# A change to a kernel

A Trainium2 kernel in raw Bass. Each change is traced through the code before it is run; then its result is given, and at the end why.

## The inputs

From the reference program:

~~~python
kernel_name = 'mk_flamingo_gated_d2_seqx_r8_3fdc34'
~~~

The reference program's inputs, by name, type and shape:

~~~text
x: float32 [4, 256, 256]
itok_BxS_13_99985: int32 [4, 256]
ctx_2048: float32 [4, 256, 256]
mask_BxSxS2_ff0: float32 [4, 256, 256]
g_xattn: float32 [2]
g_ffn: float32 [2]
L0_ffn_w_gate: float32 [1024, 256]
L0_ffn_w_up: float32 [1024, 256]
L0_ffn_w_down: float32 [256, 1024]
L1_xattn_wq: float32 [256, 256]
L1_xattn_bq: float32 [256]
L1_xattn_wk: float32 [256, 256]
L1_xattn_bk: float32 [256]
L1_xattn_wv: float32 [256, 256]
L1_xattn_bv: float32 [256]
L1_xattn_wo: float32 [256, 256]
L1_xattn_bo: float32 [256]
L1_ffn_positions: int32 [2, 128]
L1_ffn_ln1_w: float32 [256]
L1_ffn_ln2_w: float32 [256]
L1_ffn_q_w: float32 [3072, 256]
L1_ffn_kv_w: float32 [4160, 256]
L1_ffn_o_w: float32 [256, 2048]
L1_ffn_gate_w: float32 [16, 256]
L1_ffn_w1: float32 [16, 352, 256]
L1_ffn_w2: float32 [16, 256, 176]
L1_ffn_sh_gu_w: float32 [704, 256]
L1_ffn_sh_down_w: float32 [256, 352]
~~~

## The kernel

This version passes the check below. Parts that the changes do not touch are left out, as marked.

~~~python
import concourse.bass as bass
from concourse import mybir
from contextlib import ExitStack
P = 128
B, S, D = 4, 256, 256
T = B * S // P
TB = S // P
C = D // P
E0 = 4
VOCAB = 12500
F0 = 1024
FC = F0 // P
# ... lines 13 to 15 left out
NH, HD, QHD = 16, 128, 192
E1, TOPK, I1 = 16, 4, 176
SHI = 2 * I1
ROUTED = E1 * I1 // P
CH = -(-(E1 * I1 + SHI) // P)
LAST = E1 * I1 + SHI - (CH - 1) * P
WCH = 4 * P + D
MAGIC = 12582912.0
NEG = -3.0e38
SCALE = float(QHD) ** -0.5
XSCALE, WSCALE, QSCALE, HSCALE = 2.0 ** 6, 2.0 ** 8, 2.0 ** 6, 2.0 ** 2
# ... lines 27 to 29 left out
def flamingo(nc, x, itok, ctxT, mask, gates, w_gate, w_up, w_down, wq, wkT, wvT, wo, bq, bkc, bv, bo,
# ... lines 31 to 34 left out
    with ctx:
# ... lines 36 to 39 left out
        xs = sb("xs", [P, T, D])
        ctxT_sb = sb("ctxT_sb", [P, C, B * S])
        hid = sb("hid", [P, T, D])
        armK = sb("armK", [P, 16384])
        armR = sb("armR", [P, 20992])
        armW = sb("armW", [P, 3072])
        xw8 = sb("xw8", [P, 4 * C * D // 2])
# ... lines 47 to 61 left out
        wTb = armK[0:3 * E1, 15744:15744 + T * P // 2].bitcast(bf16)
        xT2 = armK[:, 12288:14336].bitcast(fp16).rearrange("p (k c n) -> p k c n", k=2, c=C)
        scores = armR[:, 0:8192].rearrange("p (r h s) -> p r h s", r=2, h=XH)
        vaug = armR[:, 8192:8192 + T * XH * XA].rearrange("p (t h a) -> p t h a", t=T, h=XH)
        probT = armR[:, 16896:20992].rearrange("p (h l n) -> p h l n", h=XH, l=TB)
        wraw = armR[:, 0:6144].rearrange("p (k n) -> p k n", k=3)
        xw = armR[:, 18944:20992].rearrange("p (k c n) -> p k c n", k=4, c=C)
        vals = armR[:, 0:8192].rearrange("p (r l n) -> p r l n", r=2, l=TB)
        attnT = armR[:, 8192:12288].bitcast(fp16).rearrange("p (h k n) -> p h k n", h=NH, k=2)
        x2buf = armW[:, 2560:3072].rearrange("p (u n) -> p u n", u=TB)
        EARLY, FIRST = 6, 11
        SB = (4, 7)
        LOADS = ((0, EARLY), (EARLY, FIRST), (FIRST, 14), (14, 19), (19, CH))
# ... lines 75 to 98 stand in the diff
        qk = armW[:, 0:1024].bitcast(fp16).rearrange("p (r k n) -> p r k n", r=2, k=2)
        probD = armW[:, 1024:1792].rearrange("p (r n) -> p r n", r=2)
# ... lines 101 to 110 left out
        hbuf = sb("hbuf", [P, 3, D])
# ... lines 112 to 126 left out
        JOB = {}
        def ask(*keys):
            for key in keys:
                JOB[key] = len(JOB)
        ask(("A", 0), ("A", 1))
        for i in range(T + 2):
            if i >= 2:
                ask(("C", i - 2))
            if i < T:
                ask(("B", i))
            if i + 2 < T:
                ask(("A", i + 2))
        for b in range(B + 1):
# ... lines 140 to 146 stand in the diff
        powin, rstd, nhalf = sb("powin", [P, JOBS]), sb("rstd", [P, JOBS]), sb("nhalf", [P, 1])
        wsum, wsc, thr = sb("wsum", [P, 3]), sb("wsc", [P, 3]), sb("thr", [P, 6])
# ... lines 149 to 154 left out
        lg = sb("lg", [P, 2, 8, E1])
        lw = sb("lw", [P, 2, 3 * E1], bf16)
        wqo = hid[:, 0:4, :].rearrange("p (k c) n -> p k c n", k=2)
        diag = hid[:, 4:6, :].rearrange("p a (i n) -> p (a i) n", i=2)
# ... lines 159 to 166 left out
        vec_step, pow_in, pow_out = sem("vec_step"), sem("pow_in"), sem("pow_out")
# ... lines 168 to 172 left out
        a_h, a_hTp, a_hTs, a_z, a_zsel, a_th, a_gu, a_guTp, a_guTs, a_y, a_x1 = (
            sem("a_" + n) for n in "h hTp hTs z zsel th gu guTp guTs y x1".split())
        b_xq, b_xqTp, b_xqTs, b_gu, b_th, b_p, b_q, b_qTp, b_qTs, b_d, b_x2 = (
            sem("b_" + n) for n in "xq xqTp xqTs gu th p q qTp qTs d x2".split())
        (c_xq, c_xqTp, c_xqTs, c_qp, c_q, c_qTp, c_qTs, c_s, c_sm, c_nm, c_p, c_pTp, c_pTs, c_pv, c_pvs, c_oT, c_o,
         c_oqTp, c_oqTs, c_op, c_x3) = (
            sem("c_" + n) for n in "xq xqTp xqTs qp q qTp qTs s sm nm p pTp pTs pv pvs oT o oqTp oqTs op x3".split())
        (d_h, d_xn, d_vo, d_vofree, d_qkp, d_qs, d_s, d_sm, d_nm, d_e, d_p, d_pTp, d_pTs, d_a, d_as) = (
            sem("d_" + n) for n in "h xn vo vofree qkp qs s sm nm e p pTp pTs a as".split())
        (e_x2, e_x2Tp, e_x2Ts, e_lg, e_lgs, e_ex, e_w, e_wTp, e_wTs, e_gu, e_wb, e_th, e_gud, e_act, e_dn, e_acc, e_yT,
         e_yt, e_out, e_prod, e_hi) = (
            sem("e_" + n) for n in "x2 x2Tp x2Ts lg lgs ex w wTp wTs gu wb th gud act dn acc yT yt out prod hi".split())
        w_hi, w_lo, d_xT2, d_qh, d_ah, trib_ready = (sem(n) for n in "w_hi w_lo d_xT2 d_qh d_ah trib_ready".split())
        NV = TB * (NH * HD // 512)
        VO = {}
        def vo_step(i):
# ... lines 189 to 201 stand in the diff
            order = [key for i in range(STEPS) for key in vo_step(i)] + LATE
            for n, key in enumerate(order):
# ... lines 204 to 210 stand in the diff
        XT2 = {key[:2]: 1 + n for n, key in enumerate([key for key in VO_ORDER if key[0] in "TX"])}
        def weights_bank(n):
            return 4 + n % 2 if n > LATE_END else 4
        def vo_bank(key):
            return 5 if key in LATE else 6 + VO[key] % 2
# ... lines 216 to 218 left out
        def misc_plan():
            uses = [("Th", 0)]
            for i in range(FRONT):
# ... lines 222 to 228 left out
        FRONT = T + 5
        MISC_USES = misc_plan()
# ... lines 231 to 234 left out
        def _(sp):
            sp.dma_start(xs[:, 0:2, :], x[:, 0:2, :]).then_inc(ld["x0"], 16)
# ... lines 237 to 241 left out
            sp.dma_start(xs[:, 2:T, :], x[:, 2:T, :]).then_inc(ld["x1"], 16)
# ... lines 243 to 248 left out
            sp.wait_ge(c_s, T * (T - TB))
            sp.dma_start(armK[:, 0:4096], kwT).then_inc(ld["kw"], 16)
            sp.wait_ge(c_s, T * T)
            sp.dma_start(armK[:, 4096:8192], qwT).then_inc(ld["qw"], 16)
            sp.wait_ge(c_pv, XG * T)
            sp.dma_start(armR[:, 16896:20992], vwT).then_inc(ld["vw"], 16)
            sp.wait_ge(c_x3, T)
            sp.dma_start(armK[:, 9216:12288], owT[:, 0:3 * PIECE]).then_inc(ld["ow"], 16)
            sp.dma_start(sel, sel_d).then_inc(ld["sel"], 16)
            for k, (lo, hi) in enumerate(LOADS):
                if k == 1:
                    sp.wait_ge(w_lo, SPLIT["v", PIECES - 1] + 1)
                    sp.dma_start(raw_piece("o", PIECES - 1), owT[:, 3 * PIECE:4 * PIECE]).then_inc(ld["ow_last"], 16)
                    sp.wait_ge(w_lo, SPLIT["o", PIECES - 1] + 1)
                    sp.wait_ge(d_vo, VO["V", B - 1, NV - 1] + 1)
                if k == 2:
                    sp.wait_ge(d_vo, VO["O", B - 1, TB - 1] + 1)
                sp.dma_start(armR[:, place[lo]:place[lo] + WCH * (hi - lo)],
                             w_moe[:, WCH * lo:WCH * hi]).then_inc(ld_moe[k], 16)
            for t in range(T):
                sp.wait_ge(e_out, t + 1)
                sp.dma_start(out[:, t, :], xs[:, t, :]).then_inc(st_out, 16)
            sp.wait_ge(st_out, 16 * T)
        @block.gpsimd
        def _(pool):
# ... lines 274 to 278 left out
            for k in range(JOBS):
                pool.wait_ge(pow_in, k + 1)
                nc.gpsimd.tensor_tensor(rstd[:, k:k + 1], powin[:, k:k + 1], nhalf[:, :], ALU.pow).then_inc(pow_out, 1)
# ... lines 282 to 287 left out
                if k in keys_at:
# ... lines 289 to 292 left out
                    if b >= 2:
                        pool.wait_ge(c_s, T * TB * (b - 1))
# ... lines 295 to 298 left out
        def _(dve):
# ... lines 300 to 305 left out
            def step(ins):
                run(ins)
                settle()
            V = nc.vector
            def ln_stats(job, src, eps):
                job = JOB[job]
                step(V.bn_stats(st[:, :], src))
                step(V.bn_aggr(mv[:, job, :], st[:, :]))
                V.tensor_scalar(powin[:, job:job + 1], mv[:, job, 1:2], eps, None, ALU.add).then_inc(pow_in, 1)
            def ln_norm(job, src, dst):
                job = JOB[job]
                dve.wait_ge(pow_out, job + 1)
                return V.tensor_scalar(dst, src, mv[:, job, 0:1], rstd[:, job:job + 1], ALU.subtract, ALU.mult)
# ... lines 319 to 335 left out
            ln_norm(("A", 0), xs[:, 0, :], hbuf[:, 0, :]).then_inc(a_h, 1)
            def values(t):
                if t == 0:
                    dve.wait_ge(vaug_zero, 1 + XG)
                    dve.wait_ge(ld["biases"], 48)
                dve.wait_ge(vproj, t + 1)
                for j in range(XG):
                    o = vaug[:, t, :, :].rearrange("p (g j) a -> p g j a", j=XG)[:, :, j, XD * j:XD * j + XD]
                    i0 = bank[6 + t % 2][:, 0:D].rearrange("p (g j d) -> p g j d", j=XG, d=XD)[:, :, j, :]
                    i1 = bvb[:, :].rearrange("p (g j d) -> p g j d", j=XG, d=XD)[:, :, j, :]
                    V.tensor_tensor(o, i0, i1, ALU.add).then_inc(v_ready, 1)
# ... lines 347 to 360 left out
            def ternary_scales():
                dve.wait_ge(wsum_ready, 1)
                step(V.tensor_scalar(wsc[:, :], bank[5][:, 0:3], 1.0 / (F0 * D), 1e-5, ALU.mult, ALU.add))
                run(V.tensor_scalar(thr[:, 0:3], wsc[:, :], 0.5, None, ALU.mult))
                run(V.tensor_scalar(thr[:, 3:6], wsc[:, :], -0.5, None, ALU.mult))
                settle()
            def ternary(k):
                dst = (gub[:, 0, :, :], gub[:, 1, :, :], dnb[:, :, :])[k].rearrange("p c n -> p (c n)")
                step(V.tensor_scalar(dst, wraw[:, k, :], thr[:, 3 + k:4 + k], None, ALU.is_lt))
                V.scalar_tensor_tensor(dst, wraw[:, k, :], thr[:, k:k + 1], dst, ALU.is_gt,
                                       ALU.subtract).then_inc(ternary_ready, 1)
# ... lines 372 to 376 left out
            def a_norm(t):
                if t >= 1:
                    dve.wait_ge(a_hTp, t)
                ln_norm(("A", t), xs[:, t, :], hbuf[:, 0, :]).then_inc(a_h, 1)
# ... lines 381 to 406 left out
            def b_front(t):
# ... lines 408 to 414 left out
                if t >= 1:
                    dve.wait_ge(b_xqTp, t)
# ... lines 417 to 436 left out
            def b_back(t):
                dve.wait_ge(b_d, t + 1)
                V.scalar_tensor_tensor(xs[:, t, :], bank[misc_bank("Dn", t)][:, 0:D], cb[:, t, 0:1], xs[:, t, :],
                                       ALU.mult, ALU.add).then_inc(b_x2, 1)
# ... lines 441 to 451 left out
            def c_query(t):
# ... lines 453 to 457 left out
                V.tensor_tensor(h, h, bqb[:, :], ALU.add).then_inc(c_q, 1)
            def c_scores(t, k):
# ... lines 460 to 464 left out
                for i in range(2):
                    h = 2 * k + i
                    V.tensor_tensor_reduce(
                        out=scores[:, t % 2, h, :], in0=bank[SB[k % 2]][:, S * i:S * i + S], in1=maskt[:, t % 2, :],
                        scale=1.0, scalar=NEG, op0=ALU.add, op1=ALU.max,
                        accum_out=mxC[:, t % 2, h:h + 1]).then_inc(c_sm, 1)
# ... lines 471 to 485 left out
            def c_back(t):
                dve.wait_ge(c_op, t + 1)
                step(V.scalar_tensor_tensor(obuf, bank[misc_bank("op", t)][:, 0:D], cc[:, t, 5:6],
                                            swb[:, 2:4, :].rearrange("p a n -> p (a n)"), ALU.mult, ALU.mult))
# ... lines 490 to 513 stand in the diff
                p = vo_bank(key)
                t = TB * b + u
                if kind != "W":
                    dve.wait_ge(d_vo, n + 1)
                if kind in "TX":
                    if n == 0:
                        dve.wait_ge(ld["ln"], 32)
                    w = ln1_sb if kind == "T" else ln2_sb
                    run(V.tensor_scalar(ctxT_sb[:, 0, P * t:P * t + P], bank[p][:, 0:P], w[:, 0:1], None, ALU.mult))
                    V.tensor_scalar(ctxT_sb[:, 1, P * t:P * t + P], bank[p][:, P:2 * P], w[:, 1:2], None,
                                    ALU.mult).then_inc(d_vofree, 1)
                    dve.wait_ge(d_vofree, n + 1)
                    full, hi, lo = (a[:, :, P * t:P * t + P] for a in (ctxT_sb, xT2[:, 0], xT2[:, 1]))
# ... lines 527 to 533 stand in the diff
                    V.scalar_tensor_tensor(hid[:, t, :], bank[p][:, 0:D], 1 / (QSCALE * WSCALE), hid[:, t, :],
                                           ALU.mult, ALU.add).then_inc(d_vofree, 1)
                    dve.wait_ge(d_vofree, n + 1)
                elif kind == "G":
                    L = lg[:, u, :, :]
                    step(V.tensor_reduce(L[:, 0, 8:9], bank[p][:, 0:E1], AX.X, ALU.max, negate=True))
                    V.tensor_scalar(L[:, 1, :], bank[p][:, 0:E1], L[:, 0, 8:9], None, ALU.add).then_inc(d_vofree, 1)
                else:
                    dve.wait_ge(e_w, t + 1)
                    dve.wait_ge(ld["sel"], 16)
                    dve.wait_ge(d_vo, n + 1)
                    V.tensor_copy(wTb[:, P * t:P * t + P], halfs(p)[0:3 * E1, 0:P]).then_inc(d_vofree, 1)
            def split_lo(kind, n):
                w = split_piece(kind, n)
                dve.wait_ge(w_hi, SPLIT[kind, n] + 1)
                V.scalar_tensor_tensor(w[:, 1, :], raw_piece(kind, n), WSCALE, w[:, 0, :], ALU.mult,
                                       ALU.subtract).then_inc(w_lo, 1)
            int8_weights()
            for i in range(FRONT):
# ... lines 553 to 565 left out
                if i in (1, 2):
                    values(T // 2 * (i - 1) + 1)
                if o:
                    c_out(i - 5)
                if i == FRONT - 1:
                    for u in range(TB):
                        vo_read(("T", 0, u))
                if s:
                    c_scores(i - 3, 2)
                if i in (1, 2):
                    values(T // 2 * (i - 1) + 2)
                if m:
                    b_back(i - 2)
# ... lines 579 to 588 stand in the diff
                    values(T // 2 * (i - 1) + 3)
                if o:
                    c_back(i - 5)
                if g:
# ... lines 593 to 598 stand in the diff
                    c_scores(i - 3, 5)
                if a:
                    b_front(i)
# ... lines 602 to 609 stand in the diff
                if i == 1:
                    ternary(2)
# ... lines 612 to 627 stand in the diff
                run(V.tensor_reduce(mxD[:, r, 0:1], bank[2 + r][:, 0:P], AX.X, ALU.max))
                step(V.tensor_reduce(mxD[:, r, 1:2], bank[2 + r][:, P:3 * P], AX.X, ALU.max))
# ... lines 630 to 640 left out
                                       qk[:, g % 2, 0, :], ALU.mult, ALU.subtract).then_inc(d_qs, 1)
            def d_attn_lo(g):
# ... lines 643 to 654 stand in the diff
                r = t % 2
                L = lg[:, r, :, :]
                mx8, pr, keep, w, r1, r2 = (L[:, i, :] for i in range(6))
                dve.wait_ge(e_ex, t + 1)
                step(V.tensor_reduce(mx8[:, 9:10], pr, AX.X, ALU.add))
                step(V.reciprocal(mx8[:, 10:11], mx8[:, 9:10]))
                step(V.tensor_scalar(pr, pr, mx8[:, 10:11], None, ALU.mult))
                step(V.max(mx8[:, 0:8], pr))
# ... lines 663 to 668 stand in the diff
                step(V.tensor_scalar(w, w, mx8[:, 10:11], None, ALU.mult))
                if t >= 2:
                    dve.wait_ge(d_vo, VO["W", t // TB - 1, r] + 1)
                step(V.tensor_copy(lw[:, r, 0:E1], w))
                step(V.tensor_tensor(r1, w, lw[:, r, 0:E1], ALU.subtract))
                step(V.tensor_copy(lw[:, r, E1:2 * E1], r1))
                step(V.tensor_tensor(r2, r1, lw[:, r, E1:2 * E1], ALU.subtract))
                V.tensor_copy(lw[:, r, 2 * E1:3 * E1], r2).then_inc(e_w, 1)
            dve.wait_ge(ld["tri"], 16)
            V.tensor_copy(trib[:, :], tri[:, :]).then_inc(trib_ready, 1)
            G = B * NH
            for i in range(STEPS):
                b, h = divmod(i, NH)
                if 4 <= i < G + 4:
# ... lines 683 to 691 stand in the diff
                if 1 <= i <= G:
# ... lines 693 to 711 stand in the diff
                half, c = divmod(n, CH)
                r, rows = n % 2, P if c < CH - 1 else LAST
                g = thE[0:rows, r, :]
                dve.wait_ge(e_th, n + 1)
                step(V.scalar_tensor_tensor(g, g, 1.0, bank[2 * r][0:rows, :], ALU.add, ALU.mult))
# ... lines 717 to 723 left out
                                           ALU.mult).then_inc(e_gud, 1)
                if FIRST <= n + AHEAD < CH:
# ... lines 726 to 740 stand in the diff
            for t in range(T):
                dve.wait_ge(e_yt, t + 1)
                step(V.scalar_tensor_tensor(hid[:, t, :], bank[t % 2][:, 0:D], YSCALE, hid[:, t, :], ALU.mult, ALU.add))
                V.scalar_tensor_tensor(xs[:, t, :], hid[:, t, :], tg[:, 3:4], xs[:, t, :], ALU.mult,
                                       ALU.add).then_inc(e_out, 1)
        @block.scalar
        def _(act):
            A = nc.scalar
            for dst, src, n in ((ident[:, :], ident_d, "consts"), (headmask[:, :], headmask_d, "consts"),
                                (gcol[:, :], gates, "gates"), (bk_sb[:, :], bkc, "cols"), (tok_i[:, :], itok, "tok"),
                                (hid[:, 0:2, :], wq, "wqo"), (hid[:, 2:4, :], wo, "wqo"),
# ... lines 752 to 759 left out
            def a_hT(t):
                act.wait_ge(a_hTp, t + 1)
# ... lines 762 to 764 left out
            def a_tanh(t):
# ... lines 766 to 768 left out
                A.activation(ubuf, zbuf, ACT.Tanh, scale=0.5).then_inc(a_th, 1)
# ... lines 770 to 774 left out
            def b_xT(t):
                act.wait_ge(b_xqTp, t + 1)
# ... lines 777 to 779 left out
            def b_tanh(t, j):
# ... lines 781 to 785 left out
                A.activation(thB[:, j, :], bank[0][:, :], ACT.Tanh, scale=cb[:, t, 3:4]).then_inc(b_th, 1)
# ... lines 787 to 817 left out
            def c_oqT(t):
                act.wait_ge(c_oqTp, t + 1)
                if t >= 1:
                    act.wait_ge(c_op, t)
# ... lines 822 to 829 left out
            def magnitudes():
                act.wait_ge(ld["raw"], 48)
                for k in range(3):
                    if k:
                        act.wait_ge(wabs_ready, k)
                    A.activation(armR[:, 6144:8192], wraw[:, k, :], ACT.Abs,
                                 accum_out=wsum[:, k:k + 1]).then_inc(wabs_ready, 1)
            def split_hi(kind, n):
                for k, (lo, hi) in enumerate(LOADS):
                    if (kind, n) == ("moe", lo):
                        act.wait_ge(ld_moe[k], 16)
                if kind in "kqv" and n == 0:
                    act.wait_ge(ld[kind + "w"], 16)
                if kind == "o":
# ... lines 844 to 849 stand in the diff
                    act.wait_ge(w_lo, SPLIT[kind, n])
                A.activation(split_piece(kind, n)[:, 0, :], raw_piece(kind, n), ACT.Copy,
                             scale=WSCALE).then_inc(w_hi, 1)
            a_hT(0)
            keys()
            for i in range(FRONT):
# ... lines 856 to 886 left out
                    c_xT(i - 2)
                if g:
# ... lines 889 to 894 stand in the diff
                if m:
                    c_qT(i - 2)
# ... lines 897 to 900 left out
                if r:
                    c_pT(i - 4, 7)
# ... lines 903 to 914 stand in the diff
                    A.activation(lg[:, u, 1, :], lg[:, u, 1, :], ACT.Exp).then_inc(e_ex, 1)
            G = B * NH
            act.wait_ge(ternary_ready, 3)
            for i in range(STEPS):
                b, h = divmod(i, NH)
                if 4 <= i < G + 4:
                    g = i - 4
                    act.wait_ge(d_a, g + 1)
# ... lines 923 to 929 stand in the diff
                    if i >= 2:
                        act.wait_ge(d_s, i - 1)
# ... lines 932 to 939 stand in the diff
                    if g >= 2:
                        act.wait_ge(d_a, g - 1)
                    copy(probDT[:, g % 2, :], bank[4][:, 0:3 * P], d_pTs)
                if 1 <= i < G + 1:
# ... lines 944 to 947 left out
                        act.wait_ge(d_pTp, g - 1)
                    A.activation(probD[:, r, 0:P], bank[2 + r][:, 0:P], ACT.Exp, bias=nmD[:, r, 0:1],
# ... lines 950 to 959 stand in the diff
                act.wait_ge(e_gu, n + 1)
                if n >= 2:
                    act.wait_ge(e_act, n - 1)
                A.activation(thE[0:rows, r, :], bank[2 * r][0:rows, :], ACT.Tanh,
# ... lines 964 to 970 stand in the diff
                else:
# ... lines 972 to 975 left out
                if c == CH - 1:
# ... lines 977 to 980 left out
        def _(pe):
# ... lines 982 to 993 left out
            def values(t):
                if t < 2:
                    pe.wait_ge(kraw_ready, 3 + t)
                else:
                    pe.wait_ge(v_ready, XG * (t - 1))
                for i in range(C):
                    last = M(bank[6 + t % 2][:, 0:D], ctxT_sb[:, i, P * t:P * t + P], xw[:, 2, i, :],
                             start=i == 0, stop=i == C - 1)
                last.then_inc(vproj, 1)
            PARTS = ((0, 0), (0, 1), (1, 0))
            def misc(kind, t):
                n = MISC[kind, t]
                if n >= 2:
                    before, tile = MISC_USES[n - 2]
                    pe.wait_ge(READER[before], tile + 1)
# ... lines 1009 to 1087 left out
            def c_score(t, k):
                c, pair = divmod(k, 4)
                n = T * t + k
                if k == 0:
                    pe.wait_ge(c_qTs, t + 1)
                    pe.wait_ge(keysm_ready, C * (t // TB + 1))
# ... lines 1094 to 1128 left out
            def c_outp(t):
# ... lines 1130 to 1133 left out
                last.then_inc(c_op, 1)
            def vo_make(key):
                kind, b, u = key
                n = VO[key]
                p = vo_bank(key)
                if key in LATE:
                    pe.wait_ge(d_vofree, n)
                elif n >= 2:
                    pe.wait_ge(d_vofree, n - 1)
                elif n:
                    pe.wait_ge(c_sm, XH * T)
                else:
                    pe.wait_ge(c_pvs, T)
                t = TB * b + u
                if kind in "TX":
                    pe.wait_ge(d_xn if kind == "T" else e_x2, t + 1)
                    h = hbuf[:, u, :] if kind == "T" else x2buf[:, u, :]
                    for c in range(C):
                        last = Tr(bank[p][:, P * c:P * c + P], h[:, P * c:P * c + P], ident[:, :])
                elif kind == "G":
                    pe.wait_ge(d_vofree, VO["X", b, u] + 1)
                    pe.wait_ge(ld["gw"], 16)
                    for i in range(C):
                        last = M(bank[p][:, 0:E1], ctxT_sb[:, i, P * t:P * t + P], gw[:, i, :], start=i == 0,
                                 stop=i == C - 1)
                elif kind == "W":
# ... lines 1160 to 1166 stand in the diff
                    for i in range(C):
                        for m, (x_, w_) in enumerate(PARTS):
                            last = M(bank[p][:, :], xT2[:, x_, i, P * t:P * t + P], w[:, w_, 512 * i:512 * i + 512],
                                     start=i == 0 and m == 0, stop=i == C - 1 and m == 2)
                else:
                    pe.wait_ge(w_lo, SPLIT["o", PIECES - 1] + 1)
                    pe.wait_ge(d_as, NH * (b + 1))
                    for h in range(NH):
                        q, at = divmod(h, NH // PIECES)
                        for m, (x_, w_) in enumerate(PARTS):
                            last = M(bank[p][:, 0:D], attnT[:, h, x_, P * u:P * u + P],
                                     split_piece("o", q)[:, w_, D * at:D * at + D],
                                     start=h == 0 and m == 0, stop=h == NH - 1 and m == 2)
                last.then_inc(d_vo, 1)
            def d_qk(g):
                b, h = divmod(g, NH)
                pe.wait_ge(d_xT2, XT2["T", b])
                if g >= 2:
                    pe.wait_ge(d_qs, g - 1)
# ... lines 1186 to 1192 stand in the diff
                        for m, (w_, x_) in enumerate(PARTS):
                            last = M(bank[g % 2][:, S * k:S * k + S],
                                     split_piece(kind, q)[:, w_, 512 * i + HD * at:512 * i + HD * at + HD],
# ... lines 1196 to 1201 left out
            for i in range(FRONT):
# ... lines 1203 to 1231 left out
                if i == 0:
# ... lines 1233 to 1236 left out
                    for k in range(2):
                        for c in range(C):
                            for n in range(C):
                                at = 512 * k + D * n + P * c
# ... lines 1241 to 1276 left out
            def d_score(g):
# ... lines 1278 to 1284 left out
                for m, (q, k) in enumerate(PARTS):
                    M(s[:, 0:P], v[:, q, 0:P], v[:, k, S:S + P], start=m == 0, stop=False)
                M(s[:, 0:P], identb[:, :], trib[:, :], start=False, stop=True)
                for m, (q, k) in enumerate(PARTS):
# ... lines 1289 to 1295 left out
                    last = Tr(bank[4][:, P * i:P * i + P], probD[:, g % 2, P * i:P * i + P], ident[:, :])
                last.then_inc(d_pTp, 1)
# ... lines 1298 to 1304 stand in the diff
                M(bank[5][:, P:S], vals[:, b % 2, 1, HD * h:HD * h + HD], probDT[:, g % 2, S:3 * P],
                  start=False, stop=True).then_inc(d_a, 1)
# ... lines 1307 to 1313 stand in the diff
                if 1 <= i < G:
                    d_qk(i)
                if 1 <= i <= G:
                    d_score(i - 1)
                if 2 <= i <= G + 1:
# ... lines 1319 to 1325 stand in the diff
            def e_down(n):
                half, c = divmod(n, CH)
                r, rows = n % 2, P if c < CH - 1 else LAST
                pe.wait_ge(e_act, n + 1)
                if n == 0:
                    pe.wait_ge(d_vofree, VO["O", B - 1, TB - 1] + 1)
                if c == 0 and half == 1:
                    pe.wait_ge(e_yT, C)
                w = split_piece("moe", c)[0:rows, :, 4 * P:WCH]
                for k in range(C):
                    for m, (a, b) in enumerate(PARTS):
                        last = M(bank[6 + k][:, :], w[:, a, P * k:P * k + P], actE[0:rows, r, b, :],
                                 start=c == 0 and m == 0, stop=c == CH - 1 and m == 2)
                last.then_inc(e_dn, 1)
            for n in range(2 * CH):
                half, c = divmod(n, CH)
                r, rows = n % 2, P if c < CH - 1 else LAST
                if half == 0:
                    pe.wait_ge(w_lo, SPLIT["moe", n] + 1)
                if n == LATE_END + 1:
                    pe.wait_ge(d_vofree, VO_END)
# ... lines 1347 to 1350 left out
                for k in range(2):
                    for i in range(C):
                        at = 2 * P * k + P * i
                        for m, (a, b) in enumerate(PARTS):
                            last = M(bank[2 * r + k][0:rows, :], split_piece("moe", c)[:, a, at:at + rows],
# ... lines 1356 to 1358 left out
                if c < ROUTED:
                    if 1 <= n <= LATE_END + 1:
                        pe.wait_ge(e_prod, n)
                    elif n >= 2:
                        pe.wait_ge(e_act, n - 1)
                    M(bank[weights_bank(n)][:, :], sel[:, P * c:P * c + P], wTb[:, 512 * half:512 * half + 512],
# ... lines 1365 to 1371 stand in the diff
            for t in range(T):
                if t < 4:
                    pe.wait_ge(e_yT, C)
                else:
# ... lines 1376 to 1381 left out
def kernel(**inputs):
# ... lines 1383 to 1407 left out
    moe = np.zeros((P, CH, WCH), np.float32)
# ... lines 1409 to 1450 left out
~~~

## The check

Each version is built for the chip and then run in the instruction-level simulator with its race detector on. The run must end, and the outputs must be finite and agree with the reference within bounds. A version can fail by a data race, a semaphore race, a deadlock, NaN or inf, wrong values, a read of memory that it has not written, or a refusal by the build. The simulator fills memory that was never written with NaN and refuses most reads of bytes that still belong to an earlier tile.

## Change 1, to the kernel above

~~~diff
--- before.py
+++ after.py
@@ -75,24 +75,28 @@
         place = [12288 + WCH * c for c in range(FIRST)] + [WCH * c for c in range(CH - FIRST)]
         PIECE = 4 * D
         PIECES = 4096 // PIECE
-        SPLITS = {}
+        PLACES = {}
         for n in range(PIECES):
-            SPLITS["k", n] = (armK, PIECE * n), (armK, PIECE * (n - 1) if n else 8192)
-        for n in range(PIECES):
-            SPLITS["q", n] = (armK, 4096 + PIECE * n), (armK, 4096 + PIECE * (n - 1))
-        for n in range(PIECES):
-            SPLITS["v", n] = (armR, 16896 + PIECE * n), (armR, 16896 + PIECE * (n - 1)) if n else (armK, 7168)
-        for n in range(PIECES):
-            SPLITS["o", n] = ((armK, 9216 + PIECE * n) if n < 3 else (armR, 19968),
-                              (armK, 9216 + PIECE * (n - 1)) if n else (xw8, 0))
+            PLACES["k", n] = (armK, PIECE * n), (armK, PIECE * (n - 1) if n else 8192)
+            PLACES["q", n] = (armK, 4096 + PIECE * n), (armK, 4096 + PIECE * (n - 1))
+            PLACES["v", n] = (armR, 16896 + PIECE * n), (armR, 16896 + PIECE * (n - 1)) if n else (xw8, 0)
+            PLACES["o", n] = ((armK, 9216 + PIECE * n) if n < 3 else (armR, 19968),
+                              (armK, 9216 + PIECE * (n - 1) if n else 7168))
         for n in range(CH):
-            SPLITS["moe", n] = (armR, place[n]), (armR, place[n - 1]) if n else (armK, 7168)
-        SPLIT = {key: n for n, key in enumerate(SPLITS)}
+            PLACES["moe", n] = (armR, place[n]), (armR, place[n - 1]) if n else (xw8, 0)
+        ORDER = ([("k", n) for n in range(PIECES)] + [("q", 0)] + [("v", n) for n in range(PIECES)]
+                 + [("q", n) for n in range(1, PIECES)] + [("o", n) for n in range(PIECES)]
+                 + [("moe", n) for n in range(CH)])
+        SPLIT_AT = {1: ("v", 2), 2: ("v", 3), 3: ("q", 1), 5: ("q", 2), 7: ("q", 3), 8: ("o", 0), 9: ("o", 1),
+                    10: ("o", 2), 11: ("o", 3)}
+        for n in range(FIRST):
+            SPLIT_AT[(B - 1) * NH + 1 + n] = ("moe", n)
+        SPLIT = {key: n for n, key in enumerate(ORDER)}
         def raw_piece(kind, n):
-            (arm, at), size = SPLITS[kind, n][0], WCH if kind == "moe" else PIECE
+            (arm, at), size = PLACES[kind, n][0], WCH if kind == "moe" else PIECE
             return arm[:, at:at + size]
         def split_piece(kind, n):
-            (arm, at), size = SPLITS[kind, n][1], WCH if kind == "moe" else PIECE
+            (arm, at), size = PLACES[kind, n][1], WCH if kind == "moe" else PIECE
             return arm[:, at:at + size].bitcast(fp16).rearrange("p (k n) -> p k n", k=2)
         gub = armW[:, 0:2048].bitcast(bf16).rearrange("p (k c n) -> p k c n", k=2, c=C)
         dnb = armW[:, 2048:3072].bitcast(bf16).rearrange("p (c n) -> p c n", c=FC)
@@ -140,7 +144,7 @@
             if b >= 2:
                 ask(*(("E", TB * (b - 2) + u) for u in range(TB)))
             if b < B:
-                ask(*((k, TB * b + u) for u in range(TB) for k in "DR"))
+                ask(*((k, TB * b + u) for k in "DR" for u in range(TB)))
         ask(*(("E", TB * (B - 1) + u) for u in range(TB)))
         JOBS = len(JOB)
         st, mv = sb("st", [P, 6]), sb("mv", [P, JOBS, 2])
@@ -189,13 +193,15 @@
             b, h = divmod(i, NH)
             todo = []
             if i == 0:
-                todo += [("T", 0, u) for u in range(TB)] + [("V", 0, u) for u in range(NV)]
+                todo += [("T", 0, u) for u in range(TB)]
+            if i < NV // 2:
+                todo += [("V", 0, u) for u in range(2 * i, 2 * i + 2)]
             if b + 1 < B and h == 11:
                 todo += [("T", b + 1, u) for u in range(TB)]
             if b + 1 < B and h >= 12:
                 todo += [("V", b + 1, u) for u in range(2 * (h - 12), 2 * (h - 12) + 2)]
-            if b >= 1 and h in (3, 7, 8, 13):
-                kind = {3: "O", 7: "X", 8: "G", 13: "W"}[h]
+            if b >= 1 and h in (3, 6, 7, 13):
+                kind = {3: "O", 6: "X", 7: "G", 13: "W"}[h]
                 todo += [(kind, b - 1, u) for u in range(TB)]
             return todo
         def vo_plan():
@@ -204,7 +210,7 @@
                 VO[key] = n
             return order
         STEPS = B * NH + 4
-        LATE_END = 8
+        LATE_END = 12
         LATE = [(kind, B - 1, u) for kind in "XGW" for u in range(TB)]
         VO_ORDER = vo_plan()
         VO_END = len(VO_ORDER)
@@ -490,24 +496,24 @@
                 step(V.tensor_tensor(obuf, obuf, bob[:, :], ALU.add))
                 V.scalar_tensor_tensor(xs[:, t, :], obuf, tg[:, 1:2], xs[:, t, :], ALU.mult,
                                        ALU.add).then_inc(c_x3, 1)
-            def d_norm(t):
-                if True:
-                    j = JOB["D", t]
-                    ln_stats(("D", t), xs[:, t, :], 1e-5)
-                    step(ln_norm(("D", t), xs[:, t, :], hid[:, t, :]))
-                    if t < 2:
-                        dve.wait_ge(a_hTp, T)
-                        dve.wait_ge(b_xqTp, T)
-                    else:
-                        dve.wait_ge(d_vo, VO["T", (t - 2) // 2, t % 2] + 1)
-                    step(V.tensor_tensor_reduce(out=hbuf[:, t % 2, :], in0=hid[:, t, :], in1=hid[:, t, :],
-                                                scale=1.0 / D, scalar=0.0, op0=ALU.mult, op1=ALU.add,
-                                                accum_out=mv[:, j + 1, 1:2]))
-                    V.tensor_scalar(powin[:, j + 1:j + 2], mv[:, j + 1, 1:2], 1e-6, None,
-                                    ALU.add).then_inc(pow_in, 1)
-                    dve.wait_ge(pow_out, j + 2)
-                    V.tensor_scalar(hbuf[:, t % 2, :], hid[:, t, :], rstd[:, j + 1:j + 2], None,
-                                    ALU.mult).then_inc(d_xn, 1)
+            def d_stats(t):
+                ln_stats(("D", t), xs[:, t, :], 1e-5)
+            def d_square(t):
+                j = JOB["R", t]
+                if t < TB:
+                    dve.wait_ge(a_hTp, T)
+                    dve.wait_ge(b_xqTp, T)
+                else:
+                    dve.wait_ge(d_vo, VO["T", t // TB - 1, t % TB] + 1)
+                step(ln_norm(("D", t), xs[:, t, :], hid[:, t, :]))
+                step(V.tensor_tensor_reduce(out=hbuf[:, t % TB, :], in0=hid[:, t, :], in1=hid[:, t, :],
+                                            scale=1.0 / D, scalar=0.0, op0=ALU.mult, op1=ALU.add,
+                                            accum_out=mv[:, j, 1:2]))
+                V.tensor_scalar(powin[:, j:j + 1], mv[:, j, 1:2], 1e-6, None, ALU.add).then_inc(pow_in, 1)
+            def d_scale(t):
+                j = JOB["R", t]
+                dve.wait_ge(pow_out, j + 1)
+                V.tensor_scalar(hbuf[:, t % TB, :], hid[:, t, :], rstd[:, j:j + 1], None, ALU.mult).then_inc(d_xn, 1)
             def vo_read(key):
                 kind, b, u = key
                 n = VO[key]
@@ -527,7 +533,7 @@
                     step(V.tensor_scalar(hi, full, XSCALE, None, ALU.mult))
                     V.scalar_tensor_tensor(lo, full, XSCALE, hi, ALU.mult, ALU.subtract).then_inc(d_xT2, 1)
                 elif kind == "V":
-                    l, q = divmod(u, NV // TB)
+                    q, l = divmod(u, TB)
                     V.tensor_scalar(vals[:, b % 2, l, 512 * q:512 * q + 512], bank[p][:, :], 1 / (XSCALE * WSCALE),
                                     None, ALU.mult).then_inc(d_vofree, 1)
                 elif kind == "O":
@@ -579,10 +585,12 @@
                     c_front(i - 2)
                 if i + 1 < T:
                     a_norm(i + 1)
+                if i == 0:
+                    ternary_scales()
+                    ternary(0)
+                    ternary(1)
                 if a:
                     x1(i)
-                if i == 0:
-                    ternary_scales()
                 if s:
                     c_scores(i - 3, 3)
                 if i in (1, 2):
@@ -593,6 +601,8 @@
                     b_hidden(i - 1, 1)
                 if s:
                     c_scores(i - 3, 4)
+                if i in (FRONT - 4, FRONT - 3):
+                    split_lo("k", 2 * (i - FRONT + 4))
                 if m:
                     c_query(i - 2)
                 if s:
@@ -602,8 +612,6 @@
                 if s:
                     c_scores(i - 3, 6)
                 if i == 0:
-                    ternary(0)
-                    ternary(1)
                     dve.wait_ge(ld["x1"], 16)
                 if g:
                     b_quant(i - 1)
@@ -612,16 +620,16 @@
                     int8_scales()
                 if s:
                     c_scores(i - 3, 7)
+                if i in (FRONT - 4, FRONT - 3):
+                    split_lo("k", 2 * (i - FRONT + 4) + 1)
                 if i + 2 < T:
                     ln_stats(("A", i + 2), xs[:, i + 2, :], 1e-5)
                 if i == FRONT - 3:
-                    for u in range(TB):
-                        d_norm(u)
-                    for n in range(PIECES):
-                        split_lo("k", n)
+                    for stage in (d_stats, d_square, d_scale):
+                        for u in range(TB):
+                            stage(u)
                 if i == FRONT - 1:
-                    for n in range(PIECES):
-                        split_lo("q", n)
+                    split_lo("q", 0)
             def d_softmax(g):
                 r = g % 2
                 dve.wait_ge(d_s, g + 1)
@@ -643,12 +651,15 @@
                 dve.wait_ge(d_ah, g + 1)
                 V.scalar_tensor_tensor(attnT[:, g % NH, 1, :], bank[5][:, 0:S], QSCALE, attnT[:, g % NH, 0, :],
                                        ALU.mult, ALU.subtract).then_inc(d_as, 1)
-            def e_norm(t):
+            def e_square(t):
                 j = JOB["E", t]
-                dve.wait_ge(d_vo, VO["X", t // TB - 1, t % TB] + 1 if t >= TB else 1)
+                if t >= TB:
+                    dve.wait_ge(d_vo, VO["X", t // TB - 1, t % TB] + 1)
                 step(V.tensor_tensor_reduce(out=x2buf[:, t % TB, :], in0=hid[:, t, :], in1=hid[:, t, :], scale=1.0 / D,
                                             scalar=0.0, op0=ALU.mult, op1=ALU.add, accum_out=mv[:, j, 1:2]))
                 V.tensor_scalar(powin[:, j:j + 1], mv[:, j, 1:2], 1e-6, None, ALU.add).then_inc(pow_in, 1)
+            def e_scale(t):
+                j = JOB["E", t]
                 dve.wait_ge(pow_out, j + 1)
                 V.tensor_scalar(x2buf[:, t % TB, :], hid[:, t, :], rstd[:, j:j + 1], None, ALU.mult).then_inc(e_x2, 1)
             def e_route(t):
@@ -663,6 +674,10 @@
                 step(V.memset(mx8[:, TOPK:8], 2.0))
                 step(V.match_replace(out=keep, in_to_replace=mx8[:, 0:8], in_values=pr, imm_value=-1.0))
                 step(V.tensor_scalar(keep, keep, 0.0, None, ALU.is_lt))
+            def e_weights(t):
+                r = t % 2
+                L = lg[:, r, :, :]
+                mx8, pr, keep, w, r1, r2 = (L[:, i, :] for i in range(6))
                 step(V.tensor_tensor(w, keep, pr, ALU.mult))
                 step(V.tensor_reduce(mx8[:, 9:10], w, AX.X, ALU.add))
                 step(V.reciprocal(mx8[:, 10:11], mx8[:, 9:10]))
@@ -683,9 +698,9 @@
                     d_attn_lo(i - 4)
                 if i == 0:
                     d_qk_lo(0)
-                    for n in range(PIECES):
-                        split_lo("v", n)
-                if h != 3:
+                    split_lo("v", 0)
+                    split_lo("v", 1)
+                if i == 3 or h != 3:
                     for key in vo_step(i):
                         if key[:2] != ("T", 0):
                             vo_read(key)
@@ -693,19 +708,19 @@
                     d_softmax(i - 1)
                 if 1 <= i < G:
                     d_qk_lo(i)
-                if i in (2, 3, 5, 6):
-                    split_lo("o", (2, 3, 5, 6).index(i))
-                if h in (5, 6) and b >= 1:
-                    e_norm(TB * (b - 1) + h - 5)
-                if h in (8, 9) and b + 1 < B:
-                    d_norm(TB * (b + 1) + h - 8)
-                if h in (10, 11) and b >= 1:
-                    e_route(TB * (b - 1) + h - 10)
                 if 1 <= i <= G:
                     d_normalise(i - 1)
-                if 0 <= i - G + NH < FIRST:
-                    split_lo("moe", i - G + NH)
-                if h == 3:
+                if i in SPLIT_AT:
+                    split_lo(*SPLIT_AT[i])
+                for u in range(TB):
+                    before, after = TB * (b - 1) + u, TB * (b + 1) + u
+                    if b >= 1 and h in (4, 5):
+                        (e_square, e_scale)[h - 4](before)
+                    if b + 1 < B and h in (5, 6, 7):
+                        (d_stats, d_square, d_scale)[h - 5](after)
+                    if b >= 1 and h in (8 + u, 10 + u):
+                        (e_route, e_weights)[(h - 8) // 2](before)
+                if i > 3 and h == 3:
                     for key in vo_step(i):
                         vo_read(key)
             for n in range(2 * CH):
@@ -726,15 +741,15 @@
                     split_lo("moe", n + AHEAD)
                 for u in range(TB):
                     t = T - TB + u
-                    if n == u:
-                        e_norm(t)
-                    if n == 2:
+                    if n in (0, 1):
+                        (e_square, e_scale)[n](t)
+                    if n == 3:
                         vo_read(("X", B - 1, u))
-                    if n == 3:
+                    if n == 4:
                         vo_read(("G", B - 1, u))
-                    if n == 4 + u:
-                        e_route(t)
-                    if n == 7:
+                    if n in (6 + u, 8 + u):
+                        (e_route, e_weights)[(n - 6) // 2](t)
+                    if n == 11:
                         vo_read(("W", B - 1, u))
                 dve.wait_ge(e_hi, n + 1)
                 V.tensor_tensor(actE[0:rows, r, 1, :], g, actE[0:rows, r, 0, :], ALU.subtract).then_inc(e_act, 1)
@@ -844,6 +859,8 @@
                     act.wait_ge(ld["ow_last" if n == PIECES - 1 else "ow"], 16)
                 if (kind, n) == ("k", 0):
                     act.wait_ge(keysm_ready, C * B)
+                if (kind, n) == ("v", 0):
+                    act.wait_ge(c_op, T)
                 if (kind, n) == ("moe", 0):
                     act.wait_ge(d_vo, VO["V", B - 1, NV - 1] + 1)
                 if SPLIT[kind, n]:
@@ -889,6 +906,8 @@
                     b_tanh(i - 1, 1)
                 if s:
                     c_exp(i - 3, 1)
+                if i in (FRONT - 4, FRONT - 3):
+                    split_hi("k", 2 * (i - FRONT + 4))
                 if r:
                     c_pT(i - 4, 4)
                     c_pT(i - 4, 5)
@@ -903,12 +922,10 @@
                     c_oT_(i - 4)
                 if s:
                     c_exp(i - 3, 3)
-                if i == FRONT - 3:
-                    for n in range(PIECES):
-                        split_hi("k", n)
+                if i in (FRONT - 4, FRONT - 3):
+                    split_hi("k", 2 * (i - FRONT + 4) + 1)
                 if i == FRONT - 1:
-                    for n in range(PIECES):
-                        split_hi("q", n)
+                    split_hi("q", 0)
             def route_exp(b):
                 for u in range(TB):
                     act.wait_ge(d_vofree, VO["G", b, u] + 1)
@@ -923,7 +940,7 @@
                     if g % NH == 0 and g:
                         act.wait_ge(d_vo, VO["O", g // NH - 1, TB - 1] + 1)
                     A.activation(attnT[:, g % NH, 0, :], bank[5][:, 0:S], ACT.Copy, scale=QSCALE).then_inc(d_ah, 1)
-                if h == 9 and b >= 1:
+                if h == 8 and b >= 1:
                     route_exp(b - 1)
                 if i < G:
                     act.wait_ge(d_qkp, i + 1)
@@ -932,8 +949,8 @@
                     A.activation(qk[:, i % 2, 0, :], bank[i % 2][:, :], ACT.Copy,
                                  scale=QSCALE / (XSCALE * WSCALE)).then_inc(d_qh, 1)
                 if i == 0:
-                    for n in range(PIECES):
-                        split_hi("v", n)
+                    split_hi("v", 0)
+                    split_hi("v", 1)
                 if 2 <= i < G + 2:
                     g = i - 2
                     act.wait_ge(d_pTp, g + 1)
@@ -950,10 +967,8 @@
                                  scale=SCALE / QSCALE ** 2, accum_out=rsD[:, r, 0:1]).then_inc(d_e, 1)
                     A.activation(probD[:, r, P:3 * P], bank[2 + r][:, P:3 * P], ACT.Exp, bias=nmD[:, r, 1:2],
                                  scale=SCALE / QSCALE ** 2, accum_out=rsD[:, r, 1:2]).then_inc(d_e, 1)
-                if i in (2, 3, 5, 6):
-                    split_hi("o", (2, 3, 5, 6).index(i))
-                if 0 <= i - G + NH < FIRST:
-                    split_hi("moe", i - G + NH)
+                if i in SPLIT_AT:
+                    split_hi(*SPLIT_AT[i])
             for n in range(2 * CH):
                 half, c = divmod(n, CH)
                 r, rows = n % 2, P if c < CH - 1 else LAST
@@ -964,7 +979,7 @@
                              scale=0.5 / (WSCALE * XSCALE)).then_inc(e_th, 1)
                 if FIRST <= n + AHEAD < CH:
                     split_hi("moe", n + AHEAD)
-                if n == 3:
+                if n == 5:
                     route_exp(B - 1)
                 if c < ROUTED:
                     act.wait_ge(e_prod, half * ROUTED + c + 1)
@@ -1160,7 +1175,7 @@
                     pe.wait_ge(e_w, t + 1)
                     last = Tr(halfs(p)[0:3 * E1, 0:P], lw[:, u, :], identb[:, :])
                 elif kind == "V":
-                    l, q = divmod(u, NV // TB)
+                    q, l = divmod(u, TB)
                     pe.wait_ge(d_xT2, XT2["T", b])
                     pe.wait_ge(w_lo, SPLIT["v", q] + 1)
                     t, w = TB * b + l, split_piece("v", q)
@@ -1186,7 +1201,7 @@
                 else:
                     pe.wait_ge(b_p, 2 * T)
                 q, at = divmod(h, NH // PIECES)
-                if b == 0:
+                if b == 0 and at == 0:
                     pe.wait_ge(w_lo, SPLIT["q", q] + 1)
                 for k, kind in enumerate("qk"):
                     for i in range(C):
@@ -1298,7 +1313,7 @@
             def d_pv(g):
                 b, h = divmod(g, NH)
                 pe.wait_ge(d_pTs, g + 1)
-                pe.wait_ge(d_vofree, VO["V", b, NV - 1] + 1)
+                pe.wait_ge(d_vofree, VO["V", b, TB * (h // (NH // PIECES)) + TB - 1] + 1)
                 if g >= 1:
                     pe.wait_ge(d_as, g)
                 M(bank[5][:, 0:S], vals[:, b % 2, 0, HD * h:HD * h + HD], probDT[:, g % 2, 0:S], start=True, stop=False)
@@ -1307,7 +1322,7 @@
             G = B * NH
             for i in range(STEPS):
                 b, h = divmod(i, NH)
-                if h != 3:
+                if i == 3 or h != 3:
                     for key in vo_step(i):
                         if key[:2] != ("T", 0):
                             vo_make(key)
@@ -1319,7 +1334,7 @@
                     d_tp(i - 2)
                 if 3 <= i <= G + 2:
                     d_pv(i - 3)
-                if h == 3:
+                if i > 3 and h == 3:
                     for key in vo_step(i):
                         if key[:2] != ("T", 0):
                             vo_make(key)
@@ -1365,7 +1380,7 @@
                       start=True, stop=True).then_inc(e_wb, 1)
                 if n >= 1:
                     e_down(n - 1)
-                for kind in {2: "X", 3: "G", 7: "W"}.get(n, ""):
+                for kind in {2: "X", 3: "G", 10: "W"}.get(n, ""):
                     for u in range(TB):
                         vo_make((kind, B - 1, u))
             e_down(2 * CH - 1)
~~~

### Trace

1. The diff, in order.
- `SPLITS` becomes `PLACES` and `ORDER`. The v0 and moe0 splits move to `xw8`, and o0 moves to `armK` 7168. `SPLIT_AT` is new. Semaphores: `w_hi`, `w_lo`.
- `JOB` order: D,D,R,R per batch (`powin`, `rstd`, `mv`).
- `vo_step`: V of batch 0 spread over i=0..3; X and G at h=6 and 7. `LATE_END` goes from 8 to 12.
- `d_norm` becomes `d_stats`, `d_square`, `d_scale` (`hid`, `hbuf`, `pow_in`, `pow_out`, `d_xn`).
- V key decoding becomes `q, l = divmod(u, TB)`, on both DVE and PE.
- Front: ternary, k and q splits are moved.
- `e_norm` and `e_route` are each split in two (`x2buf`, `lg`).
- Late phase on DVE: X read at n=3, G at n=4, route at 6 to 9, W at 11. ACT `route_exp` at n=5. PE makes X at 2, G at 3, W at 10 (bank 5, `d_vo`, `d_vofree`).
- ACT: a `c_op` wait for v0. PE: `d_qk` waits only at `at == 0`, and `d_pv` waits for its own V piece.

2. Split storage. Each piece is 1024 words, and `xw8` holds 4*2*256/2 = 1024 words. q0 goes to 3072..4096, the raw k3 place; q1..q3 go to 4096..7168; o0 goes to 7168..8192, the raw q3 place. Is a raw piece overwritten before it is read? `act.wait_ge(w_lo, SPLIT[kind, n])` makes every earlier piece in `ORDER` finish first, and `ORDER` has k3 before q0 and q3 before o0. Closed. v0 on `xw8` meets the C weights, and `act.wait_ge(c_op, T)` closes that. moe0 (768 words) over v0 waits for `VO["V", B - 1, NV - 1] + 1`. Closed.

3. Raw reloads. With v3 at index 8, SP waits `w_lo >= 9` before loading raw o3 over raw v3 (19968..20992). It waits for o3 and the last V before load k=1 covers 16896..20736. Closed.

4. Front splits, FRONT = 13. At i=9, ACT issues hi k0 after `c_exp(6,1)`, and DVE issues lo k0 after `c_scores(6,4)` and before `c_query(7)`. ACT's `c_qT(7)` comes after its hi k0. No printed wait points backward. k0 also keeps `keysm_ready` and `ld["kw"]`. The latter needs `c_s >= 48`, reached with tile 5.

5. Power jobs. Do the `pow_in` increments follow `JOB`? At i=10 they are D0, D1, R0, R1. In phase b=1, h=4 gives E0, E1, h=5 gives D4, D5, h=6 gives R4, R5. The ask at b=2 is E0, E1, D4, D5, R4, R5. In the late phase E6, E7 come at n=0. The counts match.

6. V for batch 0: NV = 8, two per step at i=0..3. Step i uses piece q=i. v0 and v1 are split at i=0, v2 at i=1, v3 at i=2, each before DVE reaches the step that reads the result. At i=3 `if i == 3 or h != 3` covers it on both engines. `d_pv(g)` for h=4 waits for V index 3, read at i=1. q1, q2, q3 are split at i=3, 5, 7, ahead of h=4, 8, 12. Closed.

7. Steady phase with b=1: O read at h=3, `e_square` h=4, `e_scale` h=5, X h=6, G h=7, `route_exp` h=8, `e_route` h=8 and 9, `e_weights` h=10 and 11, W h=13. PE and DVE handle both tiles of a kind in the same step i. For `x2buf`, DVE reuse waits for X of the earlier batch. The removed `d_vo >= 1` for t<TB is covered by the V and T reads DVE already waited for. Closed.

8. Bank 5 in the late phase: with LATE_END=12, `weights_bank(n)` is 4 up to n=12, and at n=13 PE waits `d_vofree >= VO_END`. W is read by DVE at n=11. No bank overlap appears there.

9. Late handshake for X. PE runs `{2: "X", 3: "G", 10: "W"}` at the end of iteration n and calls `vo_make` for u=0, then u=1. Both keys are in `LATE`, so each waits `pe.wait_ge(d_vofree, n)` with n = `VO[key]`. Let v = `VO["X",3,0]`. X0 needs v reads, all done before the late phase. X1 has index v+1 and needs `d_vofree >= v+1`. Which instruction gives that increment? Only the DVE read of X0, in `vo_read(("X", B - 1, u))`.

10. When does DVE read X0? Now under `if n == 3:`, formerly `n == 2`. That iteration begins with `dve.wait_ge(e_th, n + 1)`, which is `e_th >= 4`. ACT's tanh for n=3 gives the fourth `e_th` increment, and it first waits `act.wait_ge(e_gu, n + 1)`, which is `e_gu >= 4`. The fourth gate/up product is made by PE in iteration n=3. The increment itself stands in lines left out, but ACT reads `bank[2 * r]` under that count, so it belongs to that iteration's matmuls.

11. Can PE reach iteration 3 first? The `for kind` loop is in the body of iteration 2, and PE's instruction stream is sequential, with its wait for X1 blocking what follows. LDWEIGHTS pull-ahead does not let a MATMUL pass, since MATMULs start in program order by the Trainium skill's page "TensorE: Matmul & The Clock Gate". So PE X1 waits for DVE's X0 read, DVE waits for ACT tanh 3, ACT waits for PE gate/up 3, and PE gate/up 3 stands behind X1. This is a cycle.

12. Does the earlier pairing have it? There X was made at PE n=2 and read at DVE n=2, where DVE needed `e_th >= 3`, from PE's already issued gate/up 2. The old reads matched at 2, 3, 7. The new reads are 3, 4, 11 against makes at 2, 3, 10, so G and W would close the same cycle through their second tile. X is met first.

13. Weighing. Storage, job order and main-loop waits close on the printed lines. The late X cycle does not depend on timing: no schedule supplies `d_vofree >= v+1`. The forecast is a hang in the expert phase, with PE held before X of tile 7.

Verdict before the run: it deadlocks (chance of passing: 4 in 100).

### Result

The version deadlocked.

~~~text
DeadlockException: Deadlock detected!
simulate(): machine quiescent with 7 timeline(s) still parked — deadlock:
  Core 0: ACT waits for PE, PE waits for DVE, DVE waits for ACT.
  Core 0: ACT is stuck at I-5251 (EventSemaphore, just before kernel.py:978): e_gu (Sem216) is 3 and must be >= 4. PE I-10219 (Matmult, kernel.py:1370) would add 1, but comes 15 instructions after I-10203, where PE is stuck; 46 more instructions would add to it.
  Core 0: PE is stuck at I-10203 (EventSemaphore, just before kernel.py:1167): d_vofree (Sem195) is 66 and must be >= 67. DVE I-3195 (TensorScalarPtr, kernel.py:529) would add 1, but comes 5 instructions after I-3187, where DVE is stuck; 5 more instructions would add to it.
  Core 0: DVE is stuck at I-3187 (TensorScalarPtr, kernel.py:731): e_th (Sem218) is 3 and must be >= 4. ACT I-5252 (Activation, kernel.py:978) would add 1, but comes 1 instruction after I-5251, where ACT is stuck; 46 more instructions would add to it.
  Core 0: PL is stuck at I-11319 (EventSemaphore, just after kernel.py:287): barrier_Pool_Activation_PE_DVE_SP_gather (Sem96) is 0 and must be >= 4. ACT I-11310 (Drain, just after kernel.py:774) would add 1, but comes 212 instructions after I-5251, where ACT is stuck; 3 more instructions would add to it.
  Core 0: SP is stuck at I-95 (DMACopy, kernel.py:276): e_out (Sem225) is 0 and must be >= 1. DVE I-3718 (TensorScalarPtr, kernel.py:759) would add 1, but comes 290 instructions after I-3187, where DVE is stuck; 7 more instructions would add to it.
~~~

## Trying a fix

Steps 9 to 12 found it: PE holds X1 at `d_vofree` 66 of 67, DVE holds the X0 read at `e_th` 3 of 4, ACT waits at `e_gu` 3 of 4. The makes must move to the reads' iterations, X, G and W alike.

~~~diff
--- before.py
+++ after.py
@@ -1381,5 +1381,5 @@
                 if n >= 1:
                     e_down(n - 1)
-                for kind in {2: "X", 3: "G", 10: "W"}.get(n, ""):
+                for kind in {3: "X", 4: "G", 11: "W"}.get(n, ""):
                     for u in range(TB):
                         vo_make((kind, B - 1, u))
~~~

Each second make now follows the gate/up product of the iteration in which DVE reads the first tile, so the reads at 3, 4 and 11 can start. G is read before `route_exp` at 5, `e_w` is complete at 9, and W is read before PE's `VO_END` wait at 13. Bank 5 stays free through 12. A hidden fault in the remaining expert phase, in lines left out, is the residual risk. Chance of passing: 90 in 100.

The patched version passed the check.

The pass confirms that moving the three makes to 3, 4 and 11 ends the hang, and no second fault showed; the patched version was not run on a chip. It cures the fault and keeps the change's reads, giving up only the makes' lead of one iteration. The G and W parts were not tested alone. The forecast's "The makes must move" is stricter than the waits: by the printed lines only each kind's second make has to stand behind the gate/up product of the read's iteration, and the first could stay one iteration earlier (not run). In the forecast, "Bank 5 stays free through 12" holds only for the weights product, since the late makes use bank 5.

## Why change 1 failed

The rule comes from the code's waits: with one bank, a second make waits for the read of the first, so that read may need nothing that PE issues behind the second make. Before the change, makes and reads both stood at 2, 3 and 7, so each read needed from PE only work already issued. A chip would hang too: the Trainium skill's page "Debugging Trainium Hangs" lists an unsatisfiable set of semaphore waits as a cause (not run).

The trace in hindsight. Steps 9 to 11 decided it, and the result confirms their cycle. Step 12's iteration numbers hold against the removed and new lines. Step 10 rested on left-out lines for the `e_gu` increment; the message names the PE matmul that would give it and settles the point. Step 12's G and W cycles were never reached in the failing run, and the patched version removes them together with X's. Step 4's `c_qT` and `keysm_ready` remarks also lean partly on left-out lines.

To carry over. When a consumer's read of a single-bank handshake is moved to a later loop iteration, check whether the producer makes more than one item in its earlier iteration: the second make waits for a read that may need the producer's next iteration.
